# A change to a kernel

A Trainium2 kernel in raw Bass. Each change is traced through the code before it is run; then its result is given, and at the end why.

## The inputs

The reference program's inputs, by name, type and shape:

~~~text
r_dense_features: float32 [2048, 128]
ids: int32 [2048, 26]
tbl_0: float32 [1250, 128]
tbl_1: float32 [1000, 128]
tbl_2: float32 [1000, 128]
tbl_3: float32 [1000, 128]
tbl_4: float32 [125000, 128]
tbl_5: float32 [12500, 128]
tbl_6: float32 [1000, 128]
tbl_7: float32 [1000, 128]
tbl_8: float32 [1000, 128]
tbl_9: float32 [1000, 128]
tbl_10: float32 [12500, 128]
tbl_11: float32 [12500, 128]
tbl_12: float32 [12500, 128]
tbl_13: float32 [12500, 128]
tbl_14: float32 [1000, 128]
tbl_15: float32 [12500, 128]
tbl_16: float32 [1250, 128]
tbl_17: float32 [1250, 128]
tbl_18: float32 [1000, 128]
tbl_19: float32 [1250, 128]
tbl_20: float32 [12500, 128]
tbl_21: float32 [1250, 128]
tbl_22: float32 [12500, 128]
tbl_23: float32 [1250, 128]
tbl_24: float32 [1250, 128]
tbl_25: float32 [1000, 128]
W_top1: float32 [607, 512]
b_top1: float32 [512]
W_top2: float32 [512, 256]
b_top2: float32 [256]
W_top3: float32 [256, 1]
~~~

## The kernel

This version passes the check below.

~~~python
from contextlib import ExitStack
import numpy as np
import concourse.bass as bass
from concourse import mybir
F32 = mybir.dt.float32
F32R = mybir.dt.float32r
I32 = mybir.dt.int32
ALU = mybir.AluOpType
ACT = mybir.ActivationFunctionType
P = 128
D = 128
GROUP = 2 * P
ONEHOT = 6
QUAD = 4
BLOCK = 32
BANK = 512
def feature_order(rows):
    small = sorted(sorted(range(len(rows)), key=lambda f: (rows[f], f))[:ONEHOT])
    return [f for f in range(len(rows)) if f not in small], small
def pair_chunks(slots):
    return -(-(slots - 1) // QUAD)
def build_tower(nc, dense, ids, onehot_ids, tables, w1, b1, w2, b2, w3, y_out):
    SAMPLES = dense.shape[0]
    GROUPS = SAMPLES // GROUP
    NF = len(tables)
    SLOTS = NF + 1
    gathered_f, onehot_f = feature_order([t.shape[0] for t in tables])
    NX = 1 + len(gathered_f)
    PER = BANK // P
    NT = -(-NX // PER)
    BATCHES = [list(range(-(-NX * q // NT), -(-NX * (q + 1) // NT))) for q in range(NT)]
    NB = 2 * NT
    TABLE_ROWS = tables[onehot_f[0]].shape[0]
    assert all(tables[f].shape[0] == TABLE_ROWS for f in onehot_f)
    RC = 8
    RP = TABLE_ROWS // RC
    assert RP * RC == TABLE_ROWS and RP <= P
    HALVES = 2 * len(onehot_f)
    NO = -(-len(onehot_f) // 2)
    PC = pair_chunks(SLOTS)
    KC = PC + 1
    H1, H2 = w1.shape[2], w2.shape[1]
    M1, M2 = H1 // P, H2 // P
    NG = SLOTS - 1
    NF_ROWS = SLOTS - 1
    RUNS = P // QUAD
    LHS = BLOCK * (QUAD - 1) + NF_ROWS
    PARTS = 4
    IP = RUNS // PARTS
    assert M1 == 4 and IP * QUAD * NG <= 2 * BANK and BLOCK * QUAD == P
    BESIDE = {
        0: [("old", 0), ("old", 1)],
        1: [("old", 2), ("old", 3)],
        2: [("onehot", 0)],
        3: [("onehot", 1)],
        4: [("layer1", 0)],
        5: [("layer1", 1)],
        6: [("onehot", 2)],
        7: [("layer1", 2)],
        8: [("layer1", 3)],
        9: [("new", 0), ("new", 1)],
        10: [("new", 2), ("new", 3), ("layer2", 0)],
        11: [("layer3", 0)],
    }
    BESIDE_FIRST = {b: [] for b in BESIDE}
    BESIDE_FIRST[0] = [("onehot", 0)]
    BESIDE_FIRST[2] = [("onehot", 1)]
    BESIDE_FIRST[4] = [("onehot", 2)]
    BESIDE_FIRST[7] = [("new", 0), ("new", 1)]
    BESIDE_FIRST[8] = [("new", 2), ("new", 3)]
    LAST = [("old", 0), ("old", 1), ("old", 2), ("old", 3), ("layer1", 0), ("layer1", 1),
            ("layer1", 2), ("layer1", 3), ("layer2", 0), ("layer3", 0)]
    assert NB == len(BESIDE) and NO == 3
    def uses(steps):
        return [(kind, i // 2 if kind == "layer1" else i) for kind, i in steps
                if kind in ("onehot", "layer2", "layer3") or (kind == "layer1" and i % 2)]
    USES_FIRST = uses([s for b in BESIDE for s in BESIDE_FIRST[b]])
    USES = uses([s for b in BESIDE for s in BESIDE[b]])
    USES_LAST = uses(LAST)
    assert len(USES_FIRST) % 2 == len(USES) % 2
    def acc_use(g, kind, i):
        which = (kind, i // 2 if kind == "layer1" else i)
        if isinstance(g, int) and g == 0:
            return USES_FIRST.index(which)
        order = USES_LAST if isinstance(g, int) and g == GROUPS else USES
        return g * len(USES) + (order.index(which) - len(USES) + len(USES_FIRST))
    def acc_place(g, kind, i):
        order = USES
        if isinstance(g, int) and g in (0, GROUPS):
            order = USES_FIRST if g == 0 else USES_LAST
        return order.index((kind, i // 2 if kind == "layer1" else i))
    def acc_bank(g, kind, i):
        return acc_place(g, kind, i) % 2
    def acc_distance(g, kind, i):
        place = acc_place(g, kind, i)
        return 2 if place >= 2 or len(USES) % 2 == 0 else 1 + 2 * place
    with ExitStack() as ctx:
        def sb(name, shape, dt=F32):
            return ctx.enter_context(nc.sbuf_tensor(name, shape, dt))
        def psum(name, shape):
            return ctx.enter_context(nc.psum_tensor(name, shape, F32))
        def sem(name):
            return ctx.enter_context(nc.semaphore(name))
        idx = sb("idx", [P, 2, NF], I32)
        rows = sb("rows", [P, 2, NX, D])
        feats = sb("feats", [P, 2, RUNS, QUAD, BLOCK])
        onehot_idx = sb("onehot_idx", [P, len(onehot_f), GROUP], I32)
        first_row = sb("first_row", [P, 1])
        first_row_i = sb("first_row_i", [P, 1], I32)
        onehot = sb("onehot", [P, 2, RC // 2, GROUP], F32R)
        table_high = sb("table_high", [P, len(onehot_f), RC, D], F32R)
        table_low = sb("table_low", [P, len(onehot_f), RC, D], F32R)
        w1_high = sb("w1_high", [P, KC, H1], F32R)
        w1_low = sb("w1_low", [P, KC, H1], F32R)
        w2_high = sb("w2_high", [P, M1, H2], F32R)
        w2_low = sb("w2_low", [P, M1, H2], F32R)
        w3_sb = sb("w3_sb", [P, M2])
        b1_sb = sb("b1_sb", [P, M1])
        b2_sb = sb("b2_sb", [P, M2])
        pairs = sb("pairs", [P, PC, GROUP])
        z_high = sb("z_high", [P, KC, GROUP], F32R)
        z_low = sb("z_low", [P, KC, GROUP], F32R)
        h1 = sb("h1", [P, M1, GROUP])
        h1_high = sb("h1_high", [P, M1, GROUP], F32R)
        h1_low = sb("h1_low", [P, M1, GROUP], F32R)
        h2 = sb("h2", [P, M2, GROUP])
        y_sb = sb("y_sb", [1, GROUP])
        ident = sb("ident", [P, P])
        stage = sb("stage", [P, RC * D])
        STAGE = [rows[:, 1, NX - 2 * RC:NX - RC, :].rearrange("p x d -> p (x d)"),
                 rows[:, 1, NX - RC:NX, :].rearrange("p x d -> p (x d)"),
                 stage[:, :],
                 h1[:, :, :].rearrange("p m n -> p (m n)"),
                 pairs[:, 0:PC // 2 + 1, :].rearrange("p c n -> p (c n)")]
        IN_ROWS = 2
        TURNS = len(STAGE) - IN_ROWS
        second = h2[:, :, :].rearrange("p m n -> p (m n)")
        turned = psum("turned", [P, 2, BANK])
        gram = psum("gram", [P, 2, 2, BANK])
        acc = psum("acc", [P, 2, BANK])
        idx_in = [sem(f"idx_in{t}") for t in range(2)]
        dense_in = [sem(f"dense_in{t}") for t in range(2)]
        gathered = [[sem(f"gathered{t}_{q}") for q in range(NT)] for t in range(2)]
        onehot_idx_in = sem("onehot_idx_in")
        small_in = sem("small_in")
        second_in = sem("second_in")
        second_added = sem("second_added")
        piece_high_ready = sem("piece_high_ready")
        piece_ready = sem("piece_ready")
        ident_zero = sem("ident_zero")
        ident_ready = sem("ident_ready")
        numbers_made = sem("numbers_made")
        numbers_ready = sem("numbers_ready")
        cleared = sem("cleared")
        turned_ready = sem("turned_ready")
        turned_out = sem("turned_out")
        onehot_ready = sem("onehot_ready")
        onehot_used = sem("onehot_used")
        acc_ready = sem("acc_ready")
        acc_out = sem("acc_out")
        gram_ready = sem("gram_ready")
        gram_out_even = sem("gram_out_even")
        gram_out_odd = sem("gram_out_odd")
        idx_relative = sem("idx_relative")
        dense_high_ready = sem("dense_high_ready")
        dense_ready = sem("dense_ready")
        z_high_ready = sem("z_high_ready")
        z_ready = sem("z_ready")
        h1_ready = sem("h1_ready")
        y_stored = sem("y_stored")
        pool_passed = sem("pool_passed")
        sp_passed = sem("sp_passed")
        act_passed = sem("act_passed")
        pieces = []
        for n, f in enumerate(onehot_f):
            pieces.append((tables[f].rearrange("(p c) d -> p c d", c=RC),
                           table_high[0:RP, n, :, :], table_low[0:RP, n, :, :]))
        for c in range(0, KC, 2):
            e = min(c + 2, KC)
            pieces.append((w1[c:e].rearrange("c p n -> p c n"), w1_high[:, c:e, :], w1_low[:, c:e, :]))
        DENSE_PIECE = len(pieces) - 1
        pieces.append((w2.rearrange("(c p) n -> p c n", p=P), w2_high[:, :, :], w2_low[:, :, :]))
        def staged(n):
            p, a, b = pieces[n][1].shape
            k = n if n < len(STAGE) else IN_ROWS + (n - IN_ROWS) % TURNS
            return STAGE[k][0:p, 0:a * b].rearrange("p (a b) -> p a b", b=b)
        piece_in = [sem(f"piece_in{n}") for n in range(len(pieces))]
        PIECES_AT = {b: [] for b in range(NB)}
        PIECES_AT.update({0: [0, 1], 1: [2, 3], 2: [4, 5], 3: [6], 4: [7], 5: [8], 6: [9, 10]})
        assert sum(PIECES_AT.values(), []) == list(range(len(pieces)))
        def slot_columns(t, first, count):
            whole = feats[:, t, :, :, :].rearrange("p i s x -> p x s i")
            return whole[:, first:first + count, :, :]
        def by_run(v):
            return v.rearrange("p x (s i) -> p x s i", i=RUNS)
        def gram_block(k, s, j):
            n = len(range(j, NG, QUAD))
            v = gram[BLOCK * s:BLOCK * s + NF_ROWS, k, :, 0:(IP // 2) * QUAD * NG]
            v = v.rearrange("p a (i x) -> p a i x", x=QUAD * NG)
            return v[:, :, :, s * NG + j:s * NG + j + QUAD * (n - 1) + 1:QUAD], n
        def pair_block(t, part, s, j, n):
            first = t * P + s * RUNS + part * IP
            v = pairs[BLOCK * j:BLOCK * j + NF_ROWS, 0:n, first:first + IP]
            return v.rearrange("p c (a i) -> p a i c", a=2)
        block = ctx.enter_context(nc.Block())
        @block.sync
        def _(sp):
            def load_piece(n):
                if n >= len(STAGE):
                    sp.wait_ge(piece_ready, n - TURNS + 1)
                sp.dma_start(staged(n), pieces[n][0]).then_inc(piece_in[n], 16)
            def load_tile(g, t):
                at = g * GROUP + t * P
                if not (isinstance(g, int) and g == 0):
                    at = sp.snap(at)
                    for q in range(NT):
                        n = len([x for x in BATCHES[q] if x])
                        sp.wait_ge(gathered[t][q], g * (16 * n))
                        sp.sem_inc(sp_passed, 1)
                sp.dma_start(idx[:, t, :], ids[bass.ds(at, P), :]).then_inc(idx_in[t], 16)
                if not (isinstance(g, int) and g == 0):
                    sp.wait_ge(turned_ready, g * NB + (t * NT + 1 - NB))
                    sp.sem_inc(sp_passed, 1)
                sp.dma_start(rows[:, t, 0, :], dense[bass.ds(at, P), :]).then_inc(dense_in[t], 16)
            def load_onehot_idx(g):
                at = g * GROUP
                if not (isinstance(g, int) and g == 0):
                    at = sp.snap(at)
                    sp.wait_ge(onehot_ready, g * HALVES)
                    sp.sem_inc(sp_passed, 1)
                src = onehot_ids[:, bass.ds(at, GROUP)].rearrange("(o k) b -> o k b", o=1)
                sp.dma_start(onehot_idx[:, :, :], src.to_broadcast([P, len(onehot_f), GROUP]))\
                  .then_inc(onehot_idx_in, 16)
            load_tile(0, 0)
            load_onehot_idx(0)
            for n in range(2):
                load_piece(n)
            load_tile(0, 1)
            for n in range(2, len(onehot_f)):
                load_piece(n)
            for n in range(len(onehot_f), len(pieces)):
                load_piece(n)
            sp.dma_start(second, w1[KC]).then_inc(second_in, 16)
            sp.dma_start(b1_sb[:, :], b1).then_inc(small_in, 16)
            sp.dma_start(b2_sb[:, :], b2).then_inc(small_in, 16)
            sp.dma_start(w3_sb[:, :], w3).then_inc(small_in, 16)
            with sp.Fori(1, GROUPS) as g:
                load_tile(g, 0)
                load_onehot_idx(g)
                load_tile(g, 1)
        @block.gpsimd
        def _(pool):
            pool.memset(ident[:, :], 0.0).then_inc(ident_zero, 1)
            pool.iota(first_row_i[:, :], pattern=[[0, 1]], base=0, channel_multiplier=RC)\
                .then_inc(numbers_made, 1)
            pool.wait_ge(ident_zero, 1)
            pool.affine_select(out=ident[:, :], in_=ident[:, :], compare_op=ALU.not_equal, fill=1.0,
                               base=0, pattern=[[-1, P]], channel_multiplier=1).then_inc(ident_ready, 1)
            def gather_group(g, first):
                for t in range(2):
                    pool.wait_ge(idx_in[t], g * 16 + 16)
                    if first and t == 1:
                        pool.wait_ge(piece_ready, IN_ROWS)
                    for q in range(NT):
                        if not first:
                            pool.wait_ge(turned_ready, g * NB + (t * NT + q + 1 - NB))
                            pool.sem_inc(pool_passed, 1)
                        for x in BATCHES[q]:
                            if x == 0:
                                continue
                            f = gathered_f[x - 1]
                            pool.indirect_dma_start(
                                out=rows[:, t, x, :], out_offset=None, in_=tables[f],
                                in_offset=bass.IndirectOffsetOnAxis(ap=idx[:, t, f:f + 1], axis=0),
                            ).then_inc(gathered[t][q], 16)
            gather_group(0, True)
            with pool.Fori(1, GROUPS) as g:
                gather_group(g, False)
        @block.tensor
        def _(pe):
            def transposes(g, b, first):
                t, q = divmod(b, NT)
                n = len([x for x in BATCHES[q] if x])
                if q == 0:
                    pe.wait_ge(dense_in[t], g * 16 + 16)
                pe.wait_ge(gathered[t][q], g * (16 * n) + 16 * n)
                if not (first and b < 2):
                    pe.wait_ge(turned_out, g * NB + (b - 1))
                for k, x in enumerate(BATCHES[q]):
                    last = pe.transpose(turned[:, b % 2, k * P:(k + 1) * P], rows[:, t, x, :], ident[:, :])
                last.then_inc(turned_ready, 1)
            def acc_free(g, kind, i, first):
                use = acc_use(g, kind, i)
                if not (first and use < 2):
                    pe.wait_ge(acc_out, use - acc_distance(g, kind, i) + 1)
            def onehot_bank(g, i, first):
                acc_free(g, "onehot", i, first)
                for n in range(2 * i, min(2 * i + 2, len(onehot_f))):
                    out = acc[:, acc_bank(g, "onehot", i), (n % 2) * GROUP:(n % 2 + 1) * GROUP]
                    if first:
                        pe.wait_ge(piece_ready, n + 1)
                    for h in range(2):
                        pe.wait_ge(onehot_ready, g * HALVES + (2 * n + h + 1))
                        for c in range(RC // 2):
                            for part, table in enumerate((table_high, table_low)):
                                last = pe.matmul(out, lhsT=table[0:RP, n, h * (RC // 2) + c, :],
                                                 rhs=onehot[0:RP, h, c, :],
                                                 start=(h == 0 and c == 0 and part == 0),
                                                 stop=(h == 1 and c == RC // 2 - 1 and part == 1))
                        last.then_inc(onehot_used, 1)
            def gram_part(g, t, part, first):
                tile_parts = g * (2 * PARTS) + (t * PARTS + part)
                if part == 0:
                    pe.wait_ge(turned_out, g * NB + (t + 1) * NT)
                    if t == 0:
                        pe.wait_ge(acc_out, acc_use(g, "onehot", NO - 1) + 1)
                k = part % 2
                if not (first and t == 0 and part < 2):
                    done = g * PARTS + (t * (PARTS // 2) + part // 2)
                    pe.wait_ge(gram_out_odd if k else gram_out_even, done)
                for i in range(IP):
                    a, b = divmod(i, IP // 2)
                    last = pe.matmul(gram[0:LHS, k, a, b * QUAD * NG:(b + 1) * QUAD * NG],
                                     lhsT=feats[:, t, part * IP + i, :, :].rearrange("p s x -> p (s x)")[:, 0:LHS],
                                     rhs=feats[:, t, part * IP + i, :, 1:SLOTS], start=True, stop=True)
                last.then_inc(gram_ready, 1)
            def passes(out, lhs, rhs, chunks, m):
                (lh, ll), (rh, rl) = lhs, rhs
                todo = [(a, b, c) for c in range(chunks) for a, b in ((lh, rh), (lh, rl), (ll, rh))]
                for n, (a, b, c) in enumerate(todo):
                    last = pe.matmul(out, lhsT=a[:, c, m * P:(m + 1) * P], rhs=b[:, c, :],
                                     start=(n == 0), stop=(n == len(todo) - 1))
                return last
            def layer1(g, m):
                if m == 0:
                    pe.wait_ge(z_ready, g * 2)
                if m % 2 == 0:
                    acc_free(g, "layer1", m, False)
                out = acc[:, acc_bank(g, "layer1", m), (m % 2) * GROUP:(m % 2 + 1) * GROUP]
                last = passes(out, (w1_high, w1_low), (z_high, z_low), KC, m)
                if m % 2:
                    last.then_inc(acc_ready, 1)
            def layer2(g):
                pe.wait_ge(h1_ready, g * 2)
                acc_free(g, "layer2", 0, False)
                for m in range(M2):
                    out = acc[:, acc_bank(g, "layer2", 0), m * GROUP:(m + 1) * GROUP]
                    last = passes(out, (w2_high, w2_low), (h1_high, h1_low), M1, m)
                last.then_inc(acc_ready, 1)
            def layer3(g):
                pe.wait_ge(acc_out, acc_use(g, "layer2", 0) + 1)
                for c in range(M2):
                    last = pe.matmul(acc[0:1, acc_bank(g, "layer3", 0), 0:GROUP], lhsT=w3_sb[:, c:c + 1],
                                     rhs=h2[:, c, :], start=(c == 0), stop=(c == M2 - 1))
                last.then_inc(acc_ready, 1)
            def step(g, what, first=False):
                kind, i = what
                if kind == "old":
                    gram_part(g - 1, 1, i, False)
                elif kind == "new":
                    gram_part(g, 0, i, first)
                elif kind == "onehot":
                    onehot_bank(g, i, first)
                elif kind == "layer1":
                    layer1(g, i)
                elif kind == "layer2":
                    layer2(g)
                else:
                    layer3(g)
            pe.wait_ge(ident_ready, 1)
            pe.wait_ge(cleared, 1)
            for b in range(NB):
                transposes(0, b, True)
                for what in BESIDE_FIRST[b]:
                    step(0, what, True)
            pe.wait_ge(piece_ready, len(pieces))
            pe.wait_ge(small_in, 48)
            with pe.Fori(1, GROUPS) as g:
                for b in range(NB):
                    transposes(g, b, False)
                    for what in BESIDE[b]:
                        step(g, what)
            for what in LAST:
                step(GROUPS, what)
        @block.scalar
        def _(act):
            def piece_high(n):
                high = pieces[n][1]
                act.wait_ge(piece_in[n], 16)
                if n == DENSE_PIECE:
                    act.wait_ge(second_added, 1)
                act.copy(high, staged(n)).then_inc(piece_high_ready, 1)
            def turned_move(g, b, first):
                t, q = divmod(b, NT)
                act.wait_ge(turned_ready, g * NB + (b + 1))
                if not first:
                    if q == 0:
                        act.wait_ge(gram_ready, g * (2 * PARTS) + (t - 1) * PARTS)
                        act.wait_ge(dense_ready, g * 2 + (t - 1))
                xs = BATCHES[q]
                act.copy(slot_columns(t, xs[0], len(xs)),
                         by_run(turned[:, b % 2, 0:len(xs) * P].rearrange("p (x b) -> p x b", b=P)))\
                   .then_inc(turned_out, 1)
            def onehot_move(g, i, first):
                ns = range(2 * i, min(2 * i + 2, len(onehot_f)))
                act.wait_ge(onehot_used, g * HALVES + (2 * ns[-1] + 2))
                if not first and i == 0:
                    act.wait_ge(gram_ready, g * (2 * PARTS))
                src = acc[:, acc_bank(g, "onehot", i), 0:len(ns) * GROUP].rearrange("p (n b) -> p n b", n=len(ns))
                for t in range(2):
                    last = act.copy(slot_columns(t, NX + ns[0], len(ns)), by_run(src[:, :, t * P:(t + 1) * P]))
                last.then_inc(acc_out, 1)
            def gram_move(g, t, part, first):
                act.wait_ge(gram_ready, g * (2 * PARTS) + (t * PARTS + part + 1))
                if first and part == 0:
                    act.wait_ge(cleared, 2)
                for s in range(QUAD):
                    for j in range(QUAD):
                        src, n = gram_block(0, s, j)
                        last = act.copy(pair_block(t, part, s, j, n), src)
                last.then_inc(gram_out_even, 1)
            def relu1(g, half):
                act.wait_ge(acc_ready, g * 4 + (half - 3))
                for m in (2 * half, 2 * half + 1):
                    src = acc[:, acc_bank(g, "layer1", m), (m % 2) * GROUP:(m % 2 + 1) * GROUP]
                    act.activation(h1[:, m, :], src, ACT.Relu, bias=b1_sb[:, m:m + 1])
                    last = act.activation(h1_high[:, m, :], src, ACT.Relu, bias=b1_sb[:, m:m + 1])
                last.then_inc(acc_out, 1)
            def relu2(g):
                act.wait_ge(acc_ready, g * 4 - 1)
                for m in range(M2):
                    last = act.activation(h2[:, m, :], acc[:, acc_bank(g, "layer2", 0), m * GROUP:(m + 1) * GROUP],
                                          ACT.Relu, bias=b2_sb[:, m:m + 1])
                last.then_inc(acc_out, 1)
            def y_move(g, first):
                act.wait_ge(acc_ready, g * 4)
                if not first:
                    act.wait_ge(y_stored, g * 16 - 16)
                act.copy(y_sb[:, :], acc[0:1, acc_bank(g, "layer3", 0), 0:GROUP]).then_inc(acc_out, 1)
                at = (g - 1) * GROUP if isinstance(g, int) else act.snap((g - 1) * GROUP)
                act.wait_ge(acc_out, acc_use(g, "layer3", 0) + 1)
                act.sem_inc(act_passed, 1)
                act.dma_start(y_out[bass.ds(at, GROUP), :].rearrange("b o -> o b"), y_sb[:, :])\
                   .then_inc(y_stored, 16)
            def step(g, what, first=False):
                kind, i = what
                if kind == "old" and i % 2 == 0:
                    gram_move(g - 1, 1, i, g_is(g, 1))
                elif kind == "new" and i % 2 == 0:
                    gram_move(g, 0, i, first)
                elif kind == "onehot":
                    onehot_move(g, i, first)
                elif kind == "layer1" and i % 2:
                    relu1(g, i // 2)
                elif kind == "layer2":
                    relu2(g)
                elif kind == "layer3":
                    y_move(g, g_is(g, 1))
            def g_is(g, n):
                return isinstance(g, int) and g == n
            for b in range(NB):
                for n in PIECES_AT[b]:
                    piece_high(n)
                turned_move(0, b, True)
                for what in BESIDE_FIRST[b]:
                    step(0, what, True)
            act.wait_ge(small_in, 48)
            def group(g):
                for b in range(NB):
                    turned_move(g, b, False)
                    for what in BESIDE[b]:
                        step(g, what)
            group(1)
            with act.Fori(2, GROUPS) as g:
                group(g)
            for what in LAST:
                step(GROUPS, what)
            act.wait_ge(y_stored, 16 * GROUPS)
        @block.vector
        def _(dve):
            dve.memset(feats[:, :, :, :, SLOTS:BLOCK], 0.0).then_inc(cleared, 1)
            dve.wait_ge(numbers_made, 1)
            dve.tensor_copy(first_row[:, :], first_row_i[:, :]).then_inc(numbers_ready, 1)
            dve.wait_ge(numbers_ready, 1)
            def piece_low(n):
                _, high, low = pieces[n]
                if n == DENSE_PIECE:
                    dve.wait_ge(piece_in[n], 16)
                    dve.wait_ge(second_in, 16)
                    last = staged(n)[:, high.shape[1] - 1, :]
                    dve.tensor_add(last, last, second).then_inc(second_added, 1)
                dve.wait_ge(piece_high_ready, n + 1)
                dve.tensor_sub(low, staged(n), high).then_inc(piece_ready, 1)
            def half_table(g, n, first):
                if n == 0:
                    dve.wait_ge(onehot_idx_in, g * 16 + 16)
                    dve.tensor_scalar(onehot_idx[:, :, :], onehot_idx[:, :, :], first_row[:, 0:1], None,
                                      ALU.subtract).then_inc(idx_relative, 1)
                    dve.wait_ge(idx_relative, g + 1)
                if not (first and n < 2):
                    dve.wait_ge(onehot_used, g * HALVES + (n - 1))
                for c in range(RC // 2):
                    k = (n % 2) * (RC // 2) + c
                    last = dve.tensor_scalar(onehot[:, n % 2, c, :], onehot_idx[:, n // 2, :],
                                             float(k), None, ALU.is_equal)
                last.then_inc(onehot_ready, 1)
            def gram_move(g, t, part):
                dve.wait_ge(gram_ready, g * (2 * PARTS) + (t * PARTS + part + 1))
                for s in range(QUAD):
                    for j in range(QUAD):
                        src, n = gram_block(1, s, j)
                        last = dve.tensor_copy(pair_block(t, part, s, j, n), src)
                last.then_inc(gram_out_odd, 1)
            def layer1_done(g):
                return g * 4 - 2
            def split_dense(g, t, first):
                dve.wait_ge(turned_out, g * NB + (t * NT + 1))
                if not first:
                    dve.wait_ge(acc_ready, layer1_done(g))
                mine = slice(t * P, (t + 1) * P)
                high, low = by_run(z_high[:, PC:KC, mine]), by_run(z_low[:, PC:KC, mine])
                dve.tensor_copy(high, slot_columns(t, 0, 1)).then_inc(dense_high_ready, 1)
                dve.wait_ge(dense_high_ready, g * 2 + (t + 1))
                dve.tensor_sub(low, slot_columns(t, 0, 1), high).then_inc(dense_ready, 1)
            def split_pairs(g, t):
                dve.wait_ge(gram_out_even, g * PARTS + (t + 1) * (PARTS // 2))
                dve.wait_ge(gram_out_odd, g * PARTS + (t + 1) * (PARTS // 2))
                mine = slice(t * P, (t + 1) * P)
                dve.tensor_copy(z_high[:, 0:PC, mine], pairs[:, :, mine]).then_inc(z_high_ready, 1)
                dve.wait_ge(z_high_ready, g * 2 + (t + 1))
                dve.tensor_sub(z_low[:, 0:PC, mine], pairs[:, :, mine], z_high[:, 0:PC, mine])\
                   .then_inc(z_ready, 1)
            def h1_split(g, half):
                dve.wait_ge(acc_out, acc_use(g, "layer1", 2 * half) + 1)
                two = slice(2 * half, 2 * half + 2)
                dve.tensor_sub(h1_low[:, two, :], h1[:, two, :], h1_high[:, two, :]).then_inc(h1_ready, 1)
            for b in range(NB):
                for n in PIECES_AT[b]:
                    piece_low(n)
                if b == NT:
                    dve.wait_ge(piece_ready, len(pieces))
                    dve.memset(pairs[:, :, :], 0.0).then_inc(cleared, 1)
                    dve.wait_ge(cleared, 2)
                for kind, i in BESIDE_FIRST[b]:
                    if kind == "onehot":
                        for n in range(4 * i, min(4 * i + 4, HALVES)):
                            half_table(0, n, True)
                    if kind == "new" and i % 2:
                        gram_move(0, 0, i)
            split_dense(0, 0, True)
            split_dense(0, 1, True)
            half_table(1, 0, False)
            half_table(1, 1, False)
            split_pairs(0, 0)
            def group(g, last):
                gram_move(g - 1, 1, 1)
                gram_move(g - 1, 1, 3)
                half_table(g, 2, False)
                half_table(g, 3, False)
                split_pairs(g - 1, 1)
                for n in range(4, 10):
                    half_table(g, n, False)
                h1_split(g, 0)
                for n in range(10, HALVES):
                    half_table(g, n, False)
                h1_split(g, 1)
                split_dense(g, 0, False)
                gram_move(g, 0, 1)
                split_dense(g, 1, False)
                if not last:
                    half_table(g + 1, 0, False)
                    half_table(g + 1, 1, False)
                gram_move(g, 0, 3)
                split_pairs(g, 0)
            with dve.Fori(1, GROUPS - 1) as g:
                group(g, False)
            group(GROUPS - 1, True)
            gram_move(GROUPS - 1, 1, 1)
            gram_move(GROUPS - 1, 1, 3)
            split_pairs(GROUPS - 1, 1)
            h1_split(GROUPS, 0)
            h1_split(GROUPS, 1)
def kernel(**inputs):
    import concourse.bacc as bacc
    from concourse.bass_utils import run_bass_kernel_spmd
    tables = [np.ascontiguousarray(inputs[f"tbl_{f}"]) for f in range(26)]
    gathered_f, onehot_f = feature_order([t.shape[0] for t in tables])
    slots = len(tables) + 1
    feature = [0] + [f + 1 for f in gathered_f + onehot_f]
    w1 = np.asarray(inputs["W_top1"])
    number = np.full((slots, slots), -1)
    number[np.triu_indices(slots, 1)] = np.arange(slots * (slots - 1) // 2)
    chunks = pair_chunks(slots)
    laid = np.zeros((chunks + 2, P, w1.shape[1]), w1.dtype)
    for g in range(1, slots):
        c, j = divmod(g - 1, QUAD)
        for f in range(g):
            a, b = sorted((feature[f], feature[g]))
            laid[c, BLOCK * j + f] = w1[D + number[a, b]]
    laid[chunks] = w1[0:D]
    laid[chunks + 1] = w1[w1.shape[0] - D:]
    ids = np.ascontiguousarray(inputs["ids"])
    arrays = {
        "dense": np.ascontiguousarray(inputs["r_dense_features"]),
        "ids": ids,
        "onehot_ids": np.ascontiguousarray(ids.T[onehot_f]),
        "w1": laid,
        "b1": np.ascontiguousarray(np.asarray(inputs["b_top1"]).reshape(-1, P).T),
        "w2": np.ascontiguousarray(inputs["W_top2"]),
        "b2": np.ascontiguousarray(np.asarray(inputs["b_top2"]).reshape(-1, P).T),
        "w3": np.ascontiguousarray(np.asarray(inputs["W_top3"]).reshape(-1, P).T),
    }
    for f, t in enumerate(tables):
        arrays[f"tbl_{f}"] = t
    nc = bacc.Bacc("TRN2", target_bir_lowering=False, num_devices=1)
    aps = {n: nc.dram_tensor(n, a.shape, mybir.dt.from_np(a.dtype), kind="ExternalInput").ap()
           for n, a in arrays.items()}
    y = nc.dram_tensor("y", (ids.shape[0], 1), F32, kind="ExternalOutput").ap()
    build_tower(nc, aps["dense"], aps["ids"], aps["onehot_ids"], [aps[f"tbl_{f}"] for f in range(26)],
                aps["w1"], aps["b1"], aps["w2"], aps["b2"], aps["w3"], y)
    result = run_bass_kernel_spmd(nc, [arrays], core_ids=[0])
    return result.results[0]["y"]
~~~

## The check

Each version is built for the chip and then run in the instruction-level simulator with its race detector on. The run must end, and the outputs must be finite and agree with the reference within bounds. A version can fail by a data race, a semaphore race, a deadlock, NaN or inf, wrong values, a read of memory that it has not written, or a refusal by the build. The simulator fills memory that was never written with NaN and refuses most reads of bytes that still belong to an earlier tile.

## Change 1, to the kernel above

~~~diff
--- before.py
+++ after.py
@@ -36,6 +36,7 @@
     RP = TABLE_ROWS // RC
     assert RP * RC == TABLE_ROWS and RP <= P
     HALVES = 2 * len(onehot_f)
+    RING = 3
     NO = -(-len(onehot_f) // 2)
     PC = pair_chunks(SLOTS)
     KC = PC + 1
@@ -46,37 +47,28 @@
     RUNS = P // QUAD
     LHS = BLOCK * (QUAD - 1) + NF_ROWS
     PARTS = 4
+    ACC_READY = M1 // 2 + 2
     IP = RUNS // PARTS
-    assert M1 == 4 and IP * QUAD * NG <= 2 * BANK and BLOCK * QUAD == P
-    BESIDE = {
-        0: [("old", 0), ("old", 1)],
-        1: [("old", 2), ("old", 3)],
-        2: [("onehot", 0)],
-        3: [("onehot", 1)],
-        4: [("layer1", 0)],
-        5: [("layer1", 1)],
-        6: [("onehot", 2)],
-        7: [("layer1", 2)],
-        8: [("layer1", 3)],
-        9: [("new", 0), ("new", 1)],
-        10: [("new", 2), ("new", 3), ("layer2", 0)],
-        11: [("layer3", 0)],
-    }
-    BESIDE_FIRST = {b: [] for b in BESIDE}
-    BESIDE_FIRST[0] = [("onehot", 0)]
-    BESIDE_FIRST[2] = [("onehot", 1)]
-    BESIDE_FIRST[4] = [("onehot", 2)]
-    BESIDE_FIRST[7] = [("new", 0), ("new", 1)]
-    BESIDE_FIRST[8] = [("new", 2), ("new", 3)]
-    LAST = [("old", 0), ("old", 1), ("old", 2), ("old", 3), ("layer1", 0), ("layer1", 1),
-            ("layer1", 2), ("layer1", 3), ("layer2", 0), ("layer3", 0)]
-    assert NB == len(BESIDE) and NO == 3
+    assert M1 == 4 and HALVES % RING == 0 and IP * QUAD * NG <= 2 * BANK and BLOCK * QUAD == P
+    STEPS = [("old", 0), ("old", 1), ("turn", 0), ("old", 2), ("turn", 1), ("old", 3),
+             ("turn", 2), ("onehot", 0), ("turn", 3), ("onehot", 1),
+             ("turn", 4), ("layer1", 0), ("layer1", 1), ("turn", 5), ("onehot", 2),
+             ("turn", 6), ("layer1", 2), ("turn", 7), ("layer1", 3),
+             ("turn", 8), ("new", 0), ("new", 1), ("turn", 9), ("new", 2), ("layer2", 0),
+             ("turn", 10), ("new", 3), ("turn", 11), ("layer3", 0)]
+    STEPS_FIRST = [("piece", 0), ("piece", 1), ("piece", 2), ("onehot", 0), ("turn", 0), ("piece", 3),
+                   ("turn", 1), ("piece", 4), ("onehot", 1), ("piece", 5), ("turn", 2), ("onehot", 2),
+                   ("piece", 6), ("turn", 3), ("piece", 7), ("turn", 4), ("piece", 8),
+                   ("turn", 5), ("piece", 9), ("turn", 6), ("new", 0), ("new", 1),
+                   ("piece", 10), ("turn", 7), ("new", 2), ("turn", 8), ("new", 3), ("turn", 9),
+                   ("turn", 10), ("turn", 11)]
+    STEPS_LAST = [("old", 0), ("old", 1), ("old", 2), ("old", 3), ("layer1", 0), ("layer1", 1),
+                  ("layer1", 2), ("layer1", 3), ("layer2", 0), ("layer3", 0)]
+    assert NB == 12 and NO == 3 and NT == 6
     def uses(steps):
         return [(kind, i // 2 if kind == "layer1" else i) for kind, i in steps
                 if kind in ("onehot", "layer2", "layer3") or (kind == "layer1" and i % 2)]
-    USES_FIRST = uses([s for b in BESIDE for s in BESIDE_FIRST[b]])
-    USES = uses([s for b in BESIDE for s in BESIDE[b]])
-    USES_LAST = uses(LAST)
+    USES_FIRST, USES, USES_LAST = uses(STEPS_FIRST), uses(STEPS), uses(STEPS_LAST)
     assert len(USES_FIRST) % 2 == len(USES) % 2
     def acc_use(g, kind, i):
         which = (kind, i // 2 if kind == "layer1" else i)
@@ -107,7 +99,7 @@
         onehot_idx = sb("onehot_idx", [P, len(onehot_f), GROUP], I32)
         first_row = sb("first_row", [P, 1])
         first_row_i = sb("first_row_i", [P, 1], I32)
-        onehot = sb("onehot", [P, 2, RC // 2, GROUP], F32R)
+        onehot = sb("onehot", [P, RING, RC // 2, GROUP], F32R)
         table_high = sb("table_high", [P, len(onehot_f), RC, D], F32R)
         table_low = sb("table_low", [P, len(onehot_f), RC, D], F32R)
         w1_high = sb("w1_high", [P, KC, H1], F32R)
@@ -126,10 +118,8 @@
         h2 = sb("h2", [P, M2, GROUP])
         y_sb = sb("y_sb", [1, GROUP])
         ident = sb("ident", [P, P])
-        stage = sb("stage", [P, RC * D])
         STAGE = [rows[:, 1, NX - 2 * RC:NX - RC, :].rearrange("p x d -> p (x d)"),
                  rows[:, 1, NX - RC:NX, :].rearrange("p x d -> p (x d)"),
-                 stage[:, :],
                  h1[:, :, :].rearrange("p m n -> p (m n)"),
                  pairs[:, 0:PC // 2 + 1, :].rearrange("p c n -> p (c n)")]
         IN_ROWS = 2
@@ -166,6 +156,7 @@
         dense_ready = sem("dense_ready")
         z_high_ready = sem("z_high_ready")
         z_ready = sem("z_ready")
+        h1_even_out = sem("h1_even_out")
         h1_ready = sem("h1_ready")
         y_stored = sem("y_stored")
         pool_passed = sem("pool_passed")
@@ -185,9 +176,6 @@
             k = n if n < len(STAGE) else IN_ROWS + (n - IN_ROWS) % TURNS
             return STAGE[k][0:p, 0:a * b].rearrange("p (a b) -> p a b", b=b)
         piece_in = [sem(f"piece_in{n}") for n in range(len(pieces))]
-        PIECES_AT = {b: [] for b in range(NB)}
-        PIECES_AT.update({0: [0, 1], 1: [2, 3], 2: [4, 5], 3: [6], 4: [7], 5: [8], 6: [9, 10]})
-        assert sum(PIECES_AT.values(), []) == list(range(len(pieces)))
         def slot_columns(t, first, count):
             whole = feats[:, t, :, :, :].rearrange("p i s x -> p x s i")
             return whole[:, first:first + count, :, :]
@@ -304,7 +292,7 @@
                         for c in range(RC // 2):
                             for part, table in enumerate((table_high, table_low)):
                                 last = pe.matmul(out, lhsT=table[0:RP, n, h * (RC // 2) + c, :],
-                                                 rhs=onehot[0:RP, h, c, :],
+                                                 rhs=onehot[0:RP, (2 * n + h) % RING, c, :],
                                                  start=(h == 0 and c == 0 and part == 0),
                                                  stop=(h == 1 and c == RC // 2 - 1 and part == 1))
                         last.then_inc(onehot_used, 1)
@@ -341,7 +329,7 @@
                 if m % 2:
                     last.then_inc(acc_ready, 1)
             def layer2(g):
-                pe.wait_ge(h1_ready, g * 2)
+                pe.wait_ge(h1_ready, g * M1)
                 acc_free(g, "layer2", 0, False)
                 for m in range(M2):
                     out = acc[:, acc_bank(g, "layer2", 0), m * GROUP:(m + 1) * GROUP]
@@ -355,7 +343,9 @@
                 last.then_inc(acc_ready, 1)
             def step(g, what, first=False):
                 kind, i = what
-                if kind == "old":
+                if kind == "turn":
+                    transposes(g, i, first)
+                elif kind == "old":
                     gram_part(g - 1, 1, i, False)
                 elif kind == "new":
                     gram_part(g, 0, i, first)
@@ -365,22 +355,18 @@
                     layer1(g, i)
                 elif kind == "layer2":
                     layer2(g)
-                else:
+                elif kind == "layer3":
                     layer3(g)
             pe.wait_ge(ident_ready, 1)
             pe.wait_ge(cleared, 1)
-            for b in range(NB):
-                transposes(0, b, True)
-                for what in BESIDE_FIRST[b]:
-                    step(0, what, True)
+            for what in STEPS_FIRST:
+                step(0, what, True)
             pe.wait_ge(piece_ready, len(pieces))
             pe.wait_ge(small_in, 48)
             with pe.Fori(1, GROUPS) as g:
-                for b in range(NB):
-                    transposes(g, b, False)
-                    for what in BESIDE[b]:
-                        step(g, what)
-            for what in LAST:
+                for what in STEPS:
+                    step(g, what)
+            for what in STEPS_LAST:
                 step(GROUPS, what)
         @block.scalar
         def _(act):
@@ -420,20 +406,22 @@
                         last = act.copy(pair_block(t, part, s, j, n), src)
                 last.then_inc(gram_out_even, 1)
             def relu1(g, half):
-                act.wait_ge(acc_ready, g * 4 + (half - 3))
+                act.wait_ge(acc_ready, g * ACC_READY + (half + 1 - ACC_READY))
                 for m in (2 * half, 2 * half + 1):
                     src = acc[:, acc_bank(g, "layer1", m), (m % 2) * GROUP:(m % 2 + 1) * GROUP]
                     act.activation(h1[:, m, :], src, ACT.Relu, bias=b1_sb[:, m:m + 1])
                     last = act.activation(h1_high[:, m, :], src, ACT.Relu, bias=b1_sb[:, m:m + 1])
+                    if m % 2 == 0:
+                        last.then_inc(h1_even_out, 1)
                 last.then_inc(acc_out, 1)
             def relu2(g):
-                act.wait_ge(acc_ready, g * 4 - 1)
+                act.wait_ge(acc_ready, g * ACC_READY - 1)
                 for m in range(M2):
                     last = act.activation(h2[:, m, :], acc[:, acc_bank(g, "layer2", 0), m * GROUP:(m + 1) * GROUP],
                                           ACT.Relu, bias=b2_sb[:, m:m + 1])
                 last.then_inc(acc_out, 1)
             def y_move(g, first):
-                act.wait_ge(acc_ready, g * 4)
+                act.wait_ge(acc_ready, g * ACC_READY)
                 if not first:
                     act.wait_ge(y_stored, g * 16 - 16)
                 act.copy(y_sb[:, :], acc[0:1, acc_bank(g, "layer3", 0), 0:GROUP]).then_inc(acc_out, 1)
@@ -444,7 +432,11 @@
                    .then_inc(y_stored, 16)
             def step(g, what, first=False):
                 kind, i = what
-                if kind == "old" and i % 2 == 0:
+                if kind == "turn":
+                    turned_move(g, i, first)
+                elif kind == "piece":
+                    piece_high(i)
+                elif kind == "old" and i % 2 == 0:
                     gram_move(g - 1, 1, i, g_is(g, 1))
                 elif kind == "new" and i % 2 == 0:
                     gram_move(g, 0, i, first)
@@ -458,22 +450,15 @@
                     y_move(g, g_is(g, 1))
             def g_is(g, n):
                 return isinstance(g, int) and g == n
-            for b in range(NB):
-                for n in PIECES_AT[b]:
-                    piece_high(n)
-                turned_move(0, b, True)
-                for what in BESIDE_FIRST[b]:
-                    step(0, what, True)
+            for what in STEPS_FIRST:
+                step(0, what, True)
             act.wait_ge(small_in, 48)
-            def group(g):
-                for b in range(NB):
-                    turned_move(g, b, False)
-                    for what in BESIDE[b]:
-                        step(g, what)
-            group(1)
+            for what in STEPS:
+                step(1, what)
             with act.Fori(2, GROUPS) as g:
-                group(g)
-            for what in LAST:
+                for what in STEPS:
+                    step(g, what)
+            for what in STEPS_LAST:
                 step(GROUPS, what)
             act.wait_ge(y_stored, 16 * GROUPS)
         @block.vector
@@ -497,11 +482,11 @@
                     dve.tensor_scalar(onehot_idx[:, :, :], onehot_idx[:, :, :], first_row[:, 0:1], None,
                                       ALU.subtract).then_inc(idx_relative, 1)
                     dve.wait_ge(idx_relative, g + 1)
-                if not (first and n < 2):
-                    dve.wait_ge(onehot_used, g * HALVES + (n - 1))
+                if not (first and n < RING):
+                    dve.wait_ge(onehot_used, g * HALVES + (n - RING + 1))
                 for c in range(RC // 2):
                     k = (n % 2) * (RC // 2) + c
-                    last = dve.tensor_scalar(onehot[:, n % 2, c, :], onehot_idx[:, n // 2, :],
+                    last = dve.tensor_scalar(onehot[:, n % RING, c, :], onehot_idx[:, n // 2, :],
                                              float(k), None, ALU.is_equal)
                 last.then_inc(onehot_ready, 1)
             def gram_move(g, t, part):
@@ -512,7 +497,7 @@
                         last = dve.tensor_copy(pair_block(t, part, s, j, n), src)
                 last.then_inc(gram_out_odd, 1)
             def layer1_done(g):
-                return g * 4 - 2
+                return g * ACC_READY - 2
             def split_dense(g, t, first):
                 dve.wait_ge(turned_out, g * NB + (t * NT + 1))
                 if not first:
@@ -530,56 +515,57 @@
                 dve.wait_ge(z_high_ready, g * 2 + (t + 1))
                 dve.tensor_sub(z_low[:, 0:PC, mine], pairs[:, :, mine], z_high[:, 0:PC, mine])\
                    .then_inc(z_ready, 1)
-            def h1_split(g, half):
-                dve.wait_ge(acc_out, acc_use(g, "layer1", 2 * half) + 1)
-                two = slice(2 * half, 2 * half + 2)
-                dve.tensor_sub(h1_low[:, two, :], h1[:, two, :], h1_high[:, two, :]).then_inc(h1_ready, 1)
-            for b in range(NB):
-                for n in PIECES_AT[b]:
-                    piece_low(n)
-                if b == NT:
-                    dve.wait_ge(piece_ready, len(pieces))
+            def h1_split(g, m):
+                if m % 2:
+                    dve.wait_ge(acc_out, acc_use(g, "layer1", m) + 1)
+                else:
+                    dve.wait_ge(h1_even_out, g * (M1 // 2) + (m // 2 + 1 - M1 // 2))
+                dve.tensor_sub(h1_low[:, m, :], h1[:, m, :], h1_high[:, m, :]).then_inc(h1_ready, 1)
+            def step(g, what, first=False):
+                kind, i = what
+                if kind == "half":
+                    half_table(g, i, first)
+                elif kind == "next_half":
+                    half_table(g + 1, i, False)
+                elif kind == "piece":
+                    piece_low(i)
+                elif kind == "clear_pairs":
+                    dve.wait_ge(piece_ready, len(pieces) - 1)
                     dve.memset(pairs[:, :, :], 0.0).then_inc(cleared, 1)
                     dve.wait_ge(cleared, 2)
-                for kind, i in BESIDE_FIRST[b]:
-                    if kind == "onehot":
-                        for n in range(4 * i, min(4 * i + 4, HALVES)):
-                            half_table(0, n, True)
-                    if kind == "new" and i % 2:
-                        gram_move(0, 0, i)
-            split_dense(0, 0, True)
-            split_dense(0, 1, True)
-            half_table(1, 0, False)
-            half_table(1, 1, False)
-            split_pairs(0, 0)
-            def group(g, last):
-                gram_move(g - 1, 1, 1)
-                gram_move(g - 1, 1, 3)
-                half_table(g, 2, False)
-                half_table(g, 3, False)
-                split_pairs(g - 1, 1)
-                for n in range(4, 10):
-                    half_table(g, n, False)
-                h1_split(g, 0)
-                for n in range(10, HALVES):
-                    half_table(g, n, False)
-                h1_split(g, 1)
-                split_dense(g, 0, False)
-                gram_move(g, 0, 1)
-                split_dense(g, 1, False)
-                if not last:
-                    half_table(g + 1, 0, False)
-                    half_table(g + 1, 1, False)
-                gram_move(g, 0, 3)
-                split_pairs(g, 0)
+                elif kind == "old":
+                    gram_move(g - 1, 1, i)
+                elif kind == "new":
+                    gram_move(g, 0, i)
+                elif kind == "split_old":
+                    split_pairs(g - 1, 1)
+                elif kind == "split_new":
+                    split_pairs(g, 0)
+                elif kind == "dense":
+                    split_dense(g, i, first)
+                elif kind == "h1":
+                    h1_split(g, i)
+            OWN_FIRST = [("piece", 0), ("half", 0), ("half", 1), ("piece", 1), ("half", 2), ("piece", 2),
+                         ("half", 3), ("half", 4), ("piece", 3), ("half", 5), ("half", 6), ("piece", 4),
+                         ("half", 7), ("half", 8), ("piece", 5), ("half", 9), ("half", 10), ("half", 11),
+                         ("piece", 6), ("piece", 7), ("piece", 8), ("piece", 9),
+                         ("clear_pairs", 0), ("piece", 10), ("new", 1), ("new", 3), ("dense", 0), ("dense", 1),
+                         ("next_half", 0), ("next_half", 1), ("next_half", 2), ("split_new", 0)]
+            OWN = [("old", 1), ("old", 3), ("half", 3), ("half", 4), ("half", 5), ("split_old", 0),
+                   ("half", 6), ("half", 7), ("half", 8), ("half", 9), ("half", 10), ("h1", 0), ("h1", 1),
+                   ("half", 11), ("h1", 2), ("h1", 3), ("dense", 0), ("new", 1), ("dense", 1),
+                   ("next_half", 0), ("next_half", 1), ("next_half", 2), ("new", 3), ("split_new", 0)]
+            OWN_END = [what for what in OWN if what[0] != "next_half"]
+            OWN_LAST = [("old", 1), ("old", 3), ("split_old", 0), ("h1", 0), ("h1", 1), ("h1", 2), ("h1", 3)]
+            for what in OWN_FIRST:
+                step(0, what, True)
             with dve.Fori(1, GROUPS - 1) as g:
-                group(g, False)
-            group(GROUPS - 1, True)
-            gram_move(GROUPS - 1, 1, 1)
-            gram_move(GROUPS - 1, 1, 3)
-            split_pairs(GROUPS - 1, 1)
-            h1_split(GROUPS, 0)
-            h1_split(GROUPS, 1)
+                for what in OWN:
+                    step(g, what)
+            for what in OWN_END:
+                step(GROUPS - 1, what)
+            for what in OWN_LAST:
+                step(GROUPS, what)
 def kernel(**inputs):
     import concourse.bacc as bacc
     from concourse.bass_utils import run_bass_kernel_spmd
~~~

### Trace

1. The diff, hunk by hunk.
- `RING = 3` and `onehot` [P, 3, 4, 256], indexed `n % RING` and `(2 * n + h) % RING`.
- `ACC_READY = M1 // 2 + 2`; `STEPS`, `STEPS_FIRST`, `STEPS_LAST` replace `BESIDE*` and `LAST` on PE and ACT.
- The `stage` buffer goes: `STAGE` has four entries, `TURNS` is 2; `PIECES_AT` goes.
- New semaphore `h1_even_out`; `h1_split` works per m; `layer2` waits `h1_ready` for `g * M1`.
- DVE order moves to `OWN_FIRST`, `OWN`, `OWN_END`, `OWN_LAST`; `clear_pairs` waits for `len(pieces) - 1`.

2. Constants. NF=26, SLOTS=27, NX=21, NT=6, NB=12, PC=7, KC=8, HALVES=12. Pieces: six tables, four of w1, one w2, so 11, with `DENSE_PIECE` 9. `ACC_READY` is 4: two layer1 halves, layer2, layer3. `g * ACC_READY + (half + 1 - ACC_READY)` equals the old `g * 4 + (half - 3)`. `onehot` gains 4 KiB per partition and `stage` gives back 4 KiB, so the space is unchanged.

3. Accumulator uses. `USES_FIRST` is onehot 0, 1, 2. `USES` is onehot 0, onehot 1, layer1 pair 0, onehot 2, layer1 pair 1, layer2, layer3: seven, in the former order; the last list has four. Place 0 reuses the bank of the previous place 6 at distance 1, and place 1 that of place 5 at distance 3. After the first group, place 0 follows place 2 and place 1 follows place 1, again distances 1 and 3. Both match `acc_distance`, so the `acc_free` waits still clear each bank.

4. Staging. Slots are 0, 1, then h1 and pairs alternately: 2,4,6,8,10 in h1 and 3,5,7,9 in pairs. Each holds 1024 words: h1 is 4·256, pairs has 4 chunks of 256. Could a load overwrite an unread piece? `sp.wait_ge(piece_ready, n - TURNS + 1)`: n=4 waits 3 (piece 2 done), n=10 waits 9 (piece 8 done). `piece_low` waits for `piece_high_ready` before its subtract, so ACT's read is finished too.

5. Could the load of `second` hang? It follows piece 10, which waits only for 9, pieces 0 to 8. Piece 9 then finds `second_in`, adds, and lets ACT copy. No cycle.

6. `clear_pairs` after 10 pieces: the last piece in pairs is 9, so both its readers have finished; piece 10 lies in h1. DVE waits `cleared` 2 itself, and ACT's first `gram_move` has `act.wait_ge(cleared, 2)`. ACT reaches "new" 0 only after its piece 9, on which DVE's clear depends, so this also cannot block. The first h1 write by `relu1(1)` comes after layer1(1), which PE issues after `piece_ready` 11.

7. Ring. `half_table` waits `onehot_used >= g*12 + n - 2`. For n=3, g=0 that is 1: half 0, the previous tenant of slot 0. For g=1, n=0 it is 10: half 9, slot 0. Since 12 % 3 is 0, slots line up across groups. PE's reads use the same index and wait `onehot_ready` 2n+h+1. `OWN_FIRST` makes 0 to 11 and then three of group 1; `OWN` makes 3 to 11 and three of the next; `OWN_END` makes none. Every half is made once.

8. Prologue, does it deadlock? DVE half 3 waits used 1, which PE's onehot 0 gives after piece 1 and half 0. ACT does pieces 0, 1, 2, then onehot 0 at used 4; DVE reaches half 3 after piece 2. DVE piece 3 needs ACT's onehot 0, turn 0, piece 3: half 3 and half 4 are already before it, and PE turns 0 after onehot 0. DVE half 6 needs used 4. Piece 4 precedes half 7, and ACT does piece 4 before onehot 1, so used 8 is reachable. Piece 5 lies after ACT's onehot 1. Half 11 needs used 9, whose half 8 and piece 5 come earlier. PE turn 2 waits turned_out 1, turn 3 waits 2; ACT's turns 0 and 1 have no later dependence.

9. Prologue end. PE "new" 2 waits gram_out_even 1 from ACT "new" 0; "new" 3 waits gram_out_odd 1 from DVE "new" 1, after piece 10, which ACT does before turn 7. The t=1 gathers need `piece_ready` 2 alone. next_half waits for index load 1, behind `onehot_ready` 12 and first-group turns. All satisfied.

10. A middle group. PE old 3 waits for DVE old 1; then turn 2 and onehot 0 read halves 0 to 3; DVE makes 3, 4, 5, waiting used 12g+1 to +3. `split_old` gives `z_ready` 2g before PE's layer1 0. Halves up to 10 wait used +8, the end of onehot 1; then h1 0 needs layer1 pair 0, which PE runs before onehot 2. ACT runs that relu before its onehot 2. Half 11 waits +9, which PE can give from half 8. No cycle.

11. Does `h1_even_out` count rightly? Two increments per group from g=1: m=0 waits 2g-1, m=2 waits 2g. Only ACT increments it, on the `h1_high` write after the `h1` write of that m; the Trainium skill describes ACT's queue as strict FIFO. While DVE reads m=0, ACT writes m=1, other bytes. Odd m waits `acc_out`.

12. Reuse of h1, h1_high, h1_low by the next group: `relu1(g+1)` waits for layer1(g+1), which PE issues after `layer2(g)`, and that waits `h1_ready` 4g, all four splits. The count is four per group from g=1. Matmuls complete in program order by the Trainium skill's TensorE page, so layer2's reads are over as well.

13. Overwrites of feats and z. ACT turn 0 waits gram_ready 8g-4 and dense_ready 2g-1; turn 6 and onehot 0 wait 8g, after PE's old 3, which precedes both. `dense` 0 waits acc_ready 4g-2 before writing z, and `split_new` follows it. Pairs of tile 0 are rewritten only after layer1(g) waited on z_ready 2g.

14. Tail of a group. ACT: turn 9, new 2, layer2, turn 10, turn 11, layer3; PE has the same order. layer2 needs h1 3, which DVE does before dense 0. PE new 3 needs DVE new 1, which waits only gram_ready; dense 1 needs turn 6. DVE new 3 comes after next_half, whose index load waits on onehot_ready 12(g+1), already reached. `OWN_LAST` with g=GROUPS covers the rest.

15. Weighing: no fault was found. The riskiest access is DVE's early read of h1 at even m, closed by `dve.wait_ge(h1_even_out, ...)` and against reuse by `pe.wait_ge(h1_ready, g * M1)`. The forecast is that the version passes.

Verdict before the run: it passes the check (chance of passing: 88 in 100).

### Result

The version passed the check.

## Why change 1 passed

A near version deadlocked:

~~~text
DeadlockException: Deadlock detected!
simulate(): machine quiescent with 52 timeline(s) still parked — deadlock:
  core 0 I-112: parked on SemWait { wait: SyncWait { sync_type: semaphore, id: 127, ant_name: Some("turned_ready"), wait_mode: sem_ge_reg, wait_value: None, wait_reg: Some("SP_tmp_109") }, receive_overhead_ns: 0 }
  core 0 I-1357: parked on SemWait { wait: SyncWait { sync_type: semaphore, id: 126, ant_name: Some("cleared"), wait_mode: sem_ge_imm, wait_value: Some(2), wait_reg: None }, receive_overhead_ns: 8 }
[cut]
~~~

From that version to this one (the hunks that bear on the fault; 6 others are left out):

~~~diff
--- before.py
+++ after.py
@@ -60,6 +60,7 @@
                    ("turn", 1), ("piece", 4), ("onehot", 1), ("piece", 5), ("turn", 2), ("onehot", 2),
                    ("piece", 6), ("turn", 3), ("piece", 7), ("turn", 4), ("piece", 8),
-                   ("turn", 5), ("new", 0), ("new", 1), ("piece", 9), ("turn", 6), ("new", 2),
-                   ("piece", 10), ("turn", 7), ("new", 3), ("turn", 8), ("turn", 9), ("turn", 10), ("turn", 11)]
+                   ("turn", 5), ("piece", 9), ("turn", 6), ("new", 0), ("new", 1),
+                   ("piece", 10), ("turn", 7), ("new", 2), ("turn", 8), ("new", 3), ("turn", 9),
+                   ("turn", 10), ("turn", 11)]
     STEPS_LAST = [("old", 0), ("old", 1), ("old", 2), ("old", 3), ("layer1", 0), ("layer1", 1),
                   ("layer1", 2), ("layer1", 3), ("layer2", 0), ("layer3", 0)]
@@ -524,5 +531,5 @@
                     piece_low(i)
                 elif kind == "clear_pairs":
-                    dve.wait_ge(piece_ready, len(pieces))
+                    dve.wait_ge(piece_ready, len(pieces) - 1)
                     dve.memset(pairs[:, :, :], 0.0).then_inc(cleared, 1)
                     dve.wait_ge(cleared, 2)
@@ -542,6 +549,6 @@
                          ("half", 3), ("half", 4), ("piece", 3), ("half", 5), ("half", 6), ("piece", 4),
                          ("half", 7), ("half", 8), ("piece", 5), ("half", 9), ("half", 10), ("half", 11),
-                         ("piece", 6), ("piece", 7), ("piece", 8), ("piece", 9), ("piece", 10),
-                         ("clear_pairs", 0), ("new", 1), ("new", 3), ("dense", 0), ("dense", 1),
+                         ("piece", 6), ("piece", 7), ("piece", 8), ("piece", 9),
+                         ("clear_pairs", 0), ("piece", 10), ("new", 1), ("new", 3), ("dense", 0), ("dense", 1),
                          ("next_half", 0), ("next_half", 1), ("next_half", 2), ("split_new", 0)]
             OWN = [("old", 1), ("old", 3), ("half", 3), ("half", 4), ("half", 5), ("split_old", 0),
~~~

The easiest place to break was the prologue hand-off between ACT and DVE over `cleared`. ACT's first `gram_move` stops at `act.wait_ge(cleared, 2)`, and only DVE's `("clear_pairs", 0)` raises that count to 2.

In the near version ACT's `STEPS_FIRST` had `("new", 0)` ahead of `("piece", 9)` and `("piece", 10)`. DVE cleared only after its own pieces 9 and 10, behind `dve.wait_ge(piece_ready, len(pieces))`, which is 11. Both pieces need `piece_high_ready` from ACT, so each engine waited for the other. The parked wait on `cleared` with value 2 is likely ACT's. The `SP_tmp_109` wait on `turned_ready` is likely a follower, a later tile load waiting for PE.

Here ACT runs piece 9 before `("new", 0)`. DVE clears after piece 9 with `len(pieces) - 1`, which is 10, so it needs nothing that ACT does after that step. Piece 10 follows on both engines. Clearing early is safe because `pairs` stages pieces 3, 5, 7 and 9 only, and piece 10 lies in `h1`. The rule is in the code: a wait must not need work queued behind it on an engine that it blocks.

The trace in hindsight. The forecast was right. Step 6 decided it, with step 4's slot list placing piece 10 in `h1`.

Step 7 says "`OWN_END` makes none", which holds only of the next group's halves: it drops the `next_half` steps and still makes halves 3 to 11 of its own group.

Step 8 is wrong in "after piece 1 and half 0": `pe.wait_ge(piece_ready, n + 1)` with n=0 asks for count 1, which is piece 0. Its "half 8 and piece 5" has the same slip: n=4 asks for count 5, met by piece 4. Neither changes the order found.

Step 9 is wrong in "need `piece_ready` 2 alone": the t=1 gathers also wait for `idx_in[1]` to reach 16.

Step 11 rested on queue order for the `h1` write before the counted `h1_high` write. The pass settles that for the checker; a chip was not run.

To carry over. When prologue steps on two engines are reordered around a clear of a staging buffer, list what each engine has queued behind its wait, and check that the clear's count needs only pieces issued before that wait and covers every piece staged there.
